# A change to a kernel

A Trainium2 kernel in raw Bass. Each change is traced through the code before it is run; then its result is given, and at the end why.

## The inputs

From the reference program:

~~~python
kernel_name = 'mk_xattn_seq_d1_seqx_r4_954da3'
~~~

The reference program's inputs, by name, type and shape:

~~~text
x: float32 [16, 112, 1024]
ctx_4096: float32 [16, 375, 1024]
L0_xattn_Wq: float32 [1024, 1024]
L0_xattn_Aq: float32 [1024, 16]
L0_xattn_Bq: float32 [16, 1024]
L0_xattn_Wk: float32 [1024, 256]
L0_xattn_Ak: float32 [1024, 16]
L0_xattn_Bk: float32 [16, 256]
L0_xattn_Wv: float32 [1024, 256]
L0_xattn_Av: float32 [1024, 16]
L0_xattn_Bv: float32 [16, 256]
L0_xattn_Wo: float32 [1024, 1024]
L0_xattn_Ao: float32 [1024, 16]
L0_xattn_Bo: float32 [16, 1024]
~~~

## The kernel

This version passes the check below. Parts that the changes do not touch are left out, as marked.

~~~python
from contextlib import ExitStack
import concourse.bass as bass
from concourse import mybir
ALU = mybir.AluOpType
ACT = mybir.ActivationFunctionType
AX = mybir.AxisListType
F32 = mybir.dt.float32
F32R = mybir.dt.float32r
B, NQ, H = 16, 112, 1024
NT = 375
NH, NKV, HD = 32, 8, 32
R = 16
LORA = 32.0 / 16.0
P = 128
KC = H // P
HALVES = 2
JH = NKV // HALVES
RH = NH // NKV
QH = RH * NQ
KVW = NKV * HD
TC = 3
TR = NT // TC
NTE = NT + 1
QG = 4
GROUPS = B // QG
SM = 1.0 / float(HD) ** 0.5
ROWS = B * NQ
OT = ROWS // P
BANK = 512
WBLK = H
assert TR * TC == NT and QH <= BANK and OT * P == ROWS and GROUPS * QG == B
STK = 3 * HD
NS = TC * JH
NN = JH * RH
STM = STK + 1
NAT = 0
STB = 2
TURN = 3
# ... lines 39 to 52 stand in the diff
COST = {"S": QH, "P": 4 * QH, "D": 4 * QH, "N": NTE, "M": 2 * NQ, "V": 3 * KVW, "T": 2 * NT, "K": 3 * NTE,
        "W": 2 * BANK, "O": 6 * BANK}
LAG = 2
OLAG = 4
def half_order(h, has):
    dense = []
    if h == 0:
        for k in range(KC):
            dense += [("V", t, k) for t in range(TC) if "V" in has]
            dense += [("T", k - LAG, 0)] if "T" in has and k >= LAG else []
    if h == 1:
        for k in range(KC):
            dense += [("K", 0, k)] if "K" in has else []
            dense += [("T", KC - LAG + k // 2, 0)] if "T" in has and k % 2 == 0 and k // 2 < LAG else []
        dense += [("K", 1, k) for k in range(KC) if "K" in has]
    for name, first in (("W0", 0), ("W1", 4), ("W2", 8)):
        if name in has:
# ... lines 70 to 76 stand in the diff
    for piece in dense:
        while plan and plan[0][2] * total <= at:
            order.append((plan[0][0], plan[0][1], 0))
            at += COST.get(plan.pop(0)[0], 0)
        order.append(piece)
        at += COST[piece[0]]
    order += [(kind, i, 0) for kind, i, _ in plan]
    assert "K" not in has or order.index(("K", 0, KC - 1)) < order.index(("E0", 0, 0))
    return order + [("E", 0, 0)]
def score_bank(i):
    return DEN if i in S_IN_DEN else STB
def at_least(eng, sem, n):
    if not isinstance(n, int) or n > 0:
        eng.wait_ge(sem, n)
def xattn_kernel(nc, x, ctxt, Wq, Aq, Bq, Wk, Ak, Bk, Wv, Av, Bv, Wo, Ao, Bo, out):
    stack = ExitStack()
    with stack:
# ... lines 94 to 101 left out
        def place(name, shape, dt, at):
            n = 4
            for s in shape[1:]:
                n *= s
            return nc.alloc_sbuf_tensor_at(name, shape, dt, offset=at), at + (n + 31) // 32 * 32
        r_small = region(512 + 128 + 128 + 2 * NQ * 4 + 512)
# ... lines 108 to 110 left out
        r_ct = region(2 * KC * QG * NQ * 4)
        r_cin = region(TC * H * 4)
        r_ks = region(2 * NKV * NTE * 4)
        r_v = region(2 * TC * KVW * 4)
        r_x = region(QG * H * 4 + 2 * QG * QH * 4)
        at = r_small
        ident, at = place("ident", [P, P], F32, at)
        ones, at = place("ones", [TR, HD], F32, at)
        maxima, at = place("maxima", [NQ, HALVES, JH * RH], F32, at)
        neg_max, at = place("neg_max", [JH * RH, HALVES, NQ], F32R, at)
        a_in, at = place("a_in", [P, KC, R], F32, at)
        a_dup, at = place("a_dup", [P, KC, 4, 32], F32, r_ab)
        b_in, at = place("b_in", [P, H], F32, at)
        wq_hi, at = place("wq_hi", [P, KC, H], F32R, r_w)
        wq_lo, at = place("wq_lo", [P, KC, H], F32R, at)
        at = r_w
        qst = [None, None]
        for par in range(2):
# ... lines 129 to 135 stand in the diff
        assert at <= r_kv
        wk_hi, at = place("wk_hi", [P, KC, KVW], F32R, r_kv)
        wk_lo, at = place("wk_lo", [P, KC, KVW], F32R, at)
        wv_hi, at = place("wv_hi", [P, KC, KVW], F32R, at)
        wv_lo, at = place("wv_lo", [P, KC, KVW], F32R, at)
        xt_hi, at = place("xt_hi", [P, KC, QG * NQ], F32R, r_ct)
        xt_lo, at = place("xt_lo", [P, KC, QG * NQ], F32R, at)
        ct_hi, at = place("ct_hi", [P, KC, NTE], F32R, r_ct)
        ct_lo, at = place("ct_lo", [P, KC, NTE], F32R, r_ct + KC * QG * NQ * 4)
        ctx_in, at = place("ctx_in", [TR, TC, H], F32, r_cin)
        wo_hi, at = place("wo_hi", [P, KC, H], F32R, r_kv)
        wo_lo, at = place("wo_lo", [P, KC, H], F32R, r_ct)
        assert at <= r_ks
        kst, v_sb = [None, None], [None, None]
        at = r_ks
        for par in range(2):
            kst[par], at = place(f"k_stack{par}", [P, NKV, NTE], F32R, at)
        at = r_v
        for par in range(2):
            v_sb[par], at = place(f"v{par}", [TR, TC, KVW], F32, at)
        x_in, at = place("x_in", [NQ, QG, H], F32, r_x)
        qev_hi, at = place("q_out_hi", [P, QG, RH, NQ], F32R, at)
        qev_lo, at = place("q_out_lo", [P, QG, RH, NQ], F32R, at)
        def staging(tag, at):
            raw = [None, None]
            wsum = [None, None]
            for par in range(2):
                raw[par], at = place(f"w_raw{tag}{par}", [P, WBLK], F32, at)
                wsum[par], at = place(f"w_sum{tag}{par}", [P, WBLK], F32, at)
            a_st, at = place(f"a_stack{tag}", [P, KC, P], F32R, at)
            b_st, at = place(f"b_stack{tag}", [P, H], F32R, at)
            return raw, wsum, a_st, b_st, at
        raw1, wsum1, ast1, bst1, at = staging("_qkv", r_ks)
# ... lines 169 to 184 stand in the diff
        ident_set = sem("ident_set")
        ones_row = sem("ones_row")
        ab_in = sem("ab_in")
        raw_in = [sem("raw_in0"), sem("raw_in1")]
        a_placed_pad = sem("a_pads")
        a_placed = sem("a_placed")
        a_turned = sem("a_turned")
# ... lines 192 to 216 left out
        q_in = [[sem(f"q_in{h}{par}") for par in range(2)] for h in range(HALVES)]
        nat_done = sem("nat_done")
        max_done = sem("max_done")
        m_turned = sem("m_turned")
        m_neg = sem("m_neg")
        m_in = [sem("m_in0"), sem("m_in1")]
        st_done = sem("st_done")
        exp_done = sem("exp_done")
# ... lines 225 to 235 stand in the diff
        o_added = sem("o_added")
        out_stored = [sem("out_stored0"), sem("out_stored1")]
        block = stack.enter_context(nc.Block())
        x_rows = x.rearrange("b q n -> (b q) n")
        out_rows = out.rearrange("b q n -> (b q) n")
        def ct_bank(b, k):
            return NAT + k % 2 if isinstance(b, int) and b == 0 else TURN
        def q_bank(g, c):
            first = isinstance(g, int) and g == 0 and c in (2, 3)
            return CTX + c % 2 if first else DENSE + c % 2
        def natural(w):
            return w.rearrange("(k p) n -> k p n", p=P)
        W_ALL = [
# ... lines 249 to 253 left out
        AB_LOADS = [16 * 5, 16 * 10, 16 * 15, 16 * (15 + NKV + 4)]
        RAW_LOADS = []
        for g in range(FIRST_BLOCK[4]):
            before = RAW_LOADS[g - 2] if g >= 2 else 0
            RAW_LOADS.append(before + 16 * (JH if g >= QKV_BLOCKS else 1))
# ... lines 259 to 262 left out
        def wait_lo(eng, g):
            eng.wait_ge(w_lo[lo_by_pool(g)], lo_count(g))
        def wait_qkv(eng):
            wait_lo(eng, QKV_BLOCKS - 1)
            wait_lo(eng, KC - 1)
        def w_block(w, n):
            if w == 0:
                return wq_hi[:, n, :], wq_lo[:, n, :]
            if w == W_O:
                return wo_hi[:, n, :], wo_lo[:, n, :]
# ... lines 273 to 289 stand in the diff
                W, A, Bm, width = W_ALL[w]
                if w:
                    sp.wait_ge(a_placed, w)
                    sp.wait_ge(b_lo, w)
                if w == W_O:
                    heads = A.rearrange("(g r d) e -> g d r e", g=NKV, r=RH)
                    for g in range(NKV):
                        half, j = g // JH, g % JH
                        sp.dma_start(a_in[j * HD:(j + 1) * HD, half * RH:(half + 1) * RH, :], heads[g]
                                     ).then_inc(ab_in, 16)
                else:
                    sp.dma_start(a_in[:, :, :], A.rearrange("(k p) r -> p k r", p=P)).then_inc(ab_in, 16)
                for quad in range(4):
                    sp.dma_start(b_in[32 * quad:32 * quad + R, 0:width], Bm).then_inc(ab_in, 16)
            def load_raw(w, n):
                W = W_ALL[w][0]
                g = FIRST_BLOCK[w] + n
                raw = raw2 if w == W_O else raw1
                if g >= 2:
                    sp.wait_ge(w_summed, g - 1)
                if w == W_O:
                    half, r = n // RH, n % RH
                    for j in range(JH):
                        row = ((half * JH + j) * RH + r) * HD
                        sp.dma_start(raw[g % 2][j * HD:(j + 1) * HD, :], W[row:row + HD, :]).then_inc(raw_in[g % 2], 16)
                elif w == 0:
                    sp.dma_start(raw[g % 2][:, :], W[n * P:(n + 1) * P, :]).then_inc(raw_in[g % 2], 16)
                else:
                    sp.dma_start(raw[g % 2][:, :].rearrange("p (k n) -> p k n", k=4),
                                 W[n * 4 * P:(n + 1) * 4 * P, :].rearrange("(k p) n -> p k n", p=P)
                                 ).then_inc(raw_in[g % 2], 16)
            def load_x(g):
                sp.dma_start(x_in[:, :, :], x[bass.ds(g * QG, QG), :, :].rearrange("b q n -> q b n")
                             ).then_inc(x_loaded, 16)
            def load_ctx(b):
                sp.dma_start(ctx_in[:, :, :],
                             ctxt[bass.ds(b, 1), :, :].rearrange("b (t p) n -> p (b t) n", p=TR)
                             ).then_inc(ctx_loaded, 16)
            sp.wait_ge(zeroed, 1)
# ... lines 329 to 337 left out
            def store_q(g, half):
                sp.wait_ge(q_lo_set, g * 2 * RH + (half + 1) * RH)
                for hl, t in ((0, qev_hi), (1, qev_lo)):
                    sp.dma_start(q_scr[hl, bass.ds(g * QG, QG), half, :, :].rearrange("b p n -> p b n"),
                                 t[:, :, :, :].bitcast(F32).rearrange("p b r q -> p b (r q)")
                                 ).then_inc(q_stored, 16)
            def next_x(g):
                sp.wait_ge(xt_turned, (g + 1) * KC)
# ... lines 346 to 354 left out
            with sp.Fori(1, GROUPS - 1) as g:
# ... lines 356 to 360 left out
            def load_q(pair, off, h):
                b = 2 * pair + off
                for n, hl in enumerate((0, 1, 0)):
                    sp.dma_start(qst[off % 2][32 * n:32 * n + HD, h * JH:(h + 1) * JH, :].bitcast(F32),
                                 q_scr[hl, bass.ds(b, 1), h, :, :].rearrange("b (j d) n -> d (b j) n", d=HD)
                                 ).then_inc(q_in[h][off % 2], 16)
            sp.wait_ge(q_stored, GROUPS * HALVES * 32)
            sp.wait_ge(q_done, GROUPS * 2 * RH)
            for off in range(2):
                for h in range(HALVES):
                    load_q(0, off, h)
            def store_attn(b, h):
# ... lines 373 to 387 stand in the diff
            def store_tile(pair, par):
                t = 2 * pair + par
                sp.wait_ge(o_added, 2 * t + 2)
                sp.dma_start(out_rows[bass.ds(t * P, P), :], res[par][:, :]).then_inc(out_stored[par], 16)
            def step(pair, off, has):
                b = 2 * pair + off
                for h in range(HALVES):
                    if "W1" in has[h]:
# ... lines 396 to 405 stand in the diff
                        elif kind == "M":
                            sp.wait_ge(m_neg, 2 * (b + 1) + h + 1)
                            sp.dma_start(qst[(off + 1) % 2][STK:STM, h * JH:(h + 1) * JH, :].bitcast(F32)
                                         .rearrange("p j (r q) -> p (j r) q", r=RH),
                                         neg_max[:, h, :].bitcast(F32)).then_inc(m_in[h], 16)
                        elif kind == "W" and i + 1 in range(2, KC):
                            load_raw(W_O, i + 1)
                        elif kind == "E" and "Q" in has[h]:
                            sp.wait_ge(st_done, NS * (2 * b + h + 1))
                            load_q(pair, off + 2, h)
            def wo_factors():
                load_raw(W_O, 0)
                load_raw(W_O, 1)
            run_steps(sp, step, wo_factors)
            load_tile(0, 1, True)
# ... lines 421 to 430 stand in the diff
                sp.wait_ge(out_stored[par], 16 * (OT // 2))
        @block.gpsimd
        def _(pool):
            def pool_lo(w, n):
                g = FIRST_BLOCK[w] + n
                pool.wait_ge(w_hi, g + 1)
                hi, lo = w_block(w, n)
# ... lines 438 to 455 left out
            def step(pair, off, has):
                b = 2 * pair + off
                for h in range(HALVES):
                    n = 2 * b + h
                    for kind, i, k in half_order(h, has[h]):
                        if kind == "S" and i == 2 * JH - 1:
                            at_least(pool, den_done, n)
                            pool.wait_ge(exp_done, NS * n + 2 * JH)
                            pool.tensor_tensor(prob_sum[:, :, :], probs[:, 0, :, :], probs[:, 1, :, :], ALU.add
                                               ).then_inc(psum_added, 1)
                        elif kind == "S" and i == NS - 1:
                            pool.wait_ge(psum_added, 2 * n + 1)
                            pool.wait_ge(exp_done, NS * (n + 1))
                            pool.tensor_tensor(prob_sum[:, :, :], prob_sum[:, :, :], probs[:, 2, :, :], ALU.add
                                               ).then_inc(psum_added, 1)
                        elif kind == "W" and lo_by_pool(QKV_BLOCKS + i):
                            pool_lo(W_O, i)
            run_steps(pool, step, lambda: None)
        @block.tensor
        def _(pe):
# ... lines 476 to 480 left out
            def turn_a(w, bank):
# ... lines 482 to 484 left out
                for k in range(KC):
                    mm = pe.transpose(ps[:, bank + k // 4, (k % 4) * P:(k % 4 + 1) * P],
                                      a_dup[:, k, :, :].rearrange("p a r -> p (a r)"), ident[:, :])
                mm.then_inc(a_turned, 1)
            def fold(w, n, bank):
# ... lines 490 to 497 left out
                for m in range(2):
                    if width == H:
                        mm = pe.matmul(ps[:, bank + m, :], a_st[:, n, :], b_st[:, m * BANK:(m + 1) * BANK],
                                       start=True, stop=True)
                    else:
                        for k in range(2):
                            mm = pe.matmul(ps[:, bank + m, k * KVW:(k + 1) * KVW], a_st[:, 4 * n + 2 * m + k, :],
                                           b_st[:, 0:KVW], start=True, stop=True)
                mm.then_inc(folded, 1)
            def turn_x(g, k):
                if k == 0:
                    pe.wait_ge(x_loaded, 16 * g + 16)
                at_least(pe, xt_lo_set, g * KC + k - 1)
                for b in range(QG):
                    mm = pe.transpose(ps[:, NAT + k % 2, b * NQ:(b + 1) * NQ], x_in[:, b, k * P:(k + 1) * P],
                                      ident[0:NQ, 0:NQ])
                mm.then_inc(xt_turned, 1)
            def q_piece(g, c, k):
                cols = slice(c * P, (c + 1) * P)
                return mm3(ps[:, q_bank(g, c), 0:QG * NQ], wq_hi[:, k, cols], wq_lo[:, k, cols],
                           xt_hi[:, k, :], xt_lo[:, k, :], k == 0, k == KC - 1)
            def q_chunk(g, c):
                if c >= 1:
                    pe.wait_ge(q_lo_set, g * 2 * RH + c - 1)
                for k in range(KC):
# ... lines 523 to 525 left out
                    if c == 2 * RH - 1:
                        if k == KC - 1:
                            mm.then_inc(q_done, 1)
                        if isinstance(g, int) and g == GROUPS - 1:
# ... lines 530 to 534 left out
            def turn_ctx(b, k):
# ... lines 536 to 538 left out
                if bank != TURN:
                    at_least(pe, ct_lo_set, k - 1)
                elif k == 0:
                    pe.wait_ge(k_lo_set, NKV * b)
                else:
                    pe.wait_ge(ct_lo_set, b * KC + k)
                for t in range(TC):
                    mm = pe.transpose(ps[:, bank, t * TR:(t + 1) * TR], ctx_in[:, t, k * P:(k + 1) * P],
# ... lines 547 to 573 left out
            with pe.Fori(1, GROUPS - 1) as g:
# ... lines 575 to 582 left out
            def step(pair, off, has):
                b = 2 * pair + off
                cur, nxt = off % 2, (off + 1) % 2
                for h in range(HALVES):
                    n = 2 * b + h
                    m = 2 * (b + 1) + h
                    for kind, i, k in half_order(h, has[h]):
                        if kind == "V":
                            if k == 0 and i == 0:
                                at_least(pe, k_lo_set, NKV * (b + 1) + JH)
                            dst = ps[0:TR, VA + i // 2, (i % 2) * KVW:(i % 2 + 1) * KVW]
                            rows = slice(i * TR, (i + 1) * TR)
# ... lines 595 to 602 left out
                        elif kind == "T":
                            turn_ctx(b + 2, i)
                        elif kind == "K":
                            if k == 0:
                                at_least(pe, v_set, 2 * (b + 1) + 2)
# ... lines 608 to 611 left out
                            cols = slice(i * P, (i + 1) * P)
                            mm = mm3(ps[:, (VA, TURN)[i], 0:NTE], wk_hi[:, k, cols], wk_lo[:, k, cols],
                                     ct_hi[:, k, :], ct_lo[:, k, :], k == 0, k == KC - 1)
                            if k == KC - 1:
                                mm.then_inc(k_done, 1)
                        elif kind == "S":
                            if i == 0:
                                pe.wait_ge(m_in[h], 16 * (b + 1))
                            same = [s for s in range(i) if score_bank(s) == score_bank(i)]
# ... lines 621 to 627 stand in the diff
                                pe.wait_ge(a_lo, W_O + 1)
                            g, c = h * JH + i % JH, i // JH
                            pe.matmul(ps[0:TR, score_bank(i), 0:QH], kst[cur][0:STM, g, c * TR:(c + 1) * TR],
                                      qst[cur][0:STM, g, :], start=True, stop=True).then_inc(st_done, 1)
                        elif kind == "N":
                            if i == 0:
                                pe.wait_ge(q_in[h][nxt], 48 * (pair + (off + 1) // 2 + 1))
                                pe.wait_ge(k_lo_set, JH * (m + 1))
                                at_least(pe, m_neg, m)
                            at_least(pe, max_done, NN * m + i - 1)
                            g, rr = h * JH + i // RH, i % RH
                            mm = pe.matmul(ps[0:NQ, NAT + i % 2, 0:NTE], qst[nxt][0:STK, g, rr * NQ:(rr + 1) * NQ],
                                           kst[nxt][0:STK, g, :], start=True, stop=True)
                            mm.then_inc(nat_done, 1)
                        elif kind == "M":
                            pe.wait_ge(max_done, NN * (m + 1))
                            pe.transpose(ps[0:JH * RH, NAT, 0:NQ], maxima[:, h, :], ident[0:NQ, 0:NQ]
                                         ).then_inc(m_turned, 1)
                        elif kind == "P":
                            pe.wait_ge(exp_done, NS * n + JH * (i + 1))
                            if i == 0:
                                at_least(pe, attn_set, n)
                                pe.wait_ge(v_set, 2 * (b + 1))
                            for j in range(JH):
                                g = h * JH + j
                                mm = pe.matmul(ps[HD * j:HD * (j + 1), CTX, 0:QH],
                                               v_sb[cur][:, i, g * HD:(g + 1) * HD], probs[:, i, j, :],
                                               start=(i == 0), stop=(i == TC - 1))
                            mm.then_inc(pv_done, 1)
                        elif kind == "D":
                            denominators(n - 1)
                        elif kind == "W":
                            if i == 0:
                                pe.wait_ge(v_set, 2 * B)
                            fold(W_O, i, FOLD_O)
                        elif kind == "O":
                            if i == 0:
                                pe.wait_ge(at_lo_set, 1)
                                pe.wait_ge(m_neg, 2 * B)
# ... lines 667 to 669 left out
            def o_piece(par, m, k, bank):
                cols = slice(m * BANK, (m + 1) * BANK)
                return mm3(ps[:, bank + m, :], at_hi[par][:, k, :], at_lo[par][:, k, :],
                           wo_hi[:, k, cols], wo_lo[:, k, cols], k == 0, k == KC - 1)
            def denominators(n):
                pe.wait_ge(psum_added, 2 * n + 2)
                for j in range(JH):
                    mm = pe.matmul(ps[HD * j:HD * (j + 1), DEN, 0:QH], ones[:, :], prob_sum[:, j, :],
                                   start=True, stop=True)
                mm.then_inc(den_done, 1)
            def wo_factors():
                turn_a(W_O, CTX)
            run_steps(pe, step, wo_factors)
            denominators(2 * B - 1)
            def tile(pair, par):
                t = 2 * pair + par
                pe.wait_ge(at_lo_set, t + 1)
                for m in range(2):
                    at_least(pe, o_added, 2 * t + m - 1)
# ... lines 689 to 693 left out
            with pe.Fori(1, OT // 2) as pair:
# ... lines 695 to 697 left out
        def _(act):
            def ab_hi(w, bank):
# ... lines 700 to 702 left out
                at_least(act, folded, FIRST_BLOCK[w])
                act.activation(b_st[:, 0:width], b_in[:, 0:width], ACT.Copy).then_inc(b_hi, 1)
                act.wait_ge(a_turned, w + 1)
                act.activation(a_st[:, :, :].rearrange("p k n -> p (k n)"),
                               ps[:, bank:bank + 2, :].rearrange("p a n -> p (a n)"), ACT.Copy, scale=LORA
                               ).then_inc(a_hi, 1)
            def block_hi(w, n):
# ... lines 710 to 712 left out
                act.activation(hi, (wsum2 if w == W_O else wsum1)[g % 2][:, :], ACT.Copy).then_inc(w_hi, 1)
            def x_hi(g, k):
                act.wait_ge(xt_turned, g * KC + k + 1)
                act.activation(xt_hi[:, k, :], ps[:, NAT + k % 2, 0:QG * NQ], ACT.Copy).then_inc(xt_hi_set, 1)
            def q_hi(g, c):
                if c % RH == 0:
                    at_least(act, q_stored, 32 * (2 * g + c // RH))
                act.wait_ge(q_done, g * 2 * RH + c + 1)
                act.activation(qev_hi[:, :, c % RH, :],
                               ps[:, q_bank(g, c), 0:QG * NQ].rearrange("p (b q) -> p b q", b=QG), ACT.Copy
                               ).then_inc(q_hi_set, 1)
            def ctx_hi(b, k):
                act.wait_ge(ct_turned, b * KC + k + 1)
                act.activation(ct_hi[:, k, 0:NT], ps[:, ct_bank(b, k), 0:NT], ACT.Copy).then_inc(ct_hi_set, 1)
            def k_hi(b, par, half, j):
                act.wait_ge(k_done, 2 * b + half + 1)
                at_least(act, st_done, NS * (2 * (b - 2) + half + 1))
                for quad in range(2):
                    op = act.activation(kst[par][HD * quad:HD * (quad + 1), half * JH + j, :],
                                        ps[HD * j:HD * (j + 1), (VA, TURN)[half], 0:NTE], ACT.Copy)
# ... lines 733 to 751 left out
            with act.Fori(1, GROUPS - 1) as g:
# ... lines 753 to 762 left out
            def step(pair, off, has):
                b = 2 * pair + off
                cur, nxt = off % 2, (off + 1) % 2
                for h in range(HALVES):
                    n = 2 * b + h
                    m = 2 * (b + 1) + h
                    for kind, i, k in half_order(h, has[h]):
                        if kind == "V" and k == KC - 1 and i >= 1:
                            act.wait_ge(v_done, 2 * (b + 1) + i)
                            wide = 2 * KVW if i == 1 else KVW
                            c0 = 0 if i == 1 else 2
                            act.activation(v_sb[nxt][:, c0:i + 1, :].rearrange("p c n -> p (c n)"),
                                           ps[0:TR, VA + i // 2, 0:wide], ACT.Copy).then_inc(v_set, 1)
                        elif kind == "T":
                            ctx_hi(b + 2, i)
                        elif kind == "E0":
                            k_hi(b + 2, cur, 0, i)
                        elif kind == "E1":
                            k_hi(b + 1, nxt, 1, i)
                        elif kind == "S":
                            c, j = i // JH, i % JH
                            act.wait_ge(st_done, NS * n + i + 1)
                            at_least(act, pv_done, 3 * n + c - 2)
# ... lines 786 to 791 stand in the diff
                            act.activation(neg_max[:, h, :], ps[0:JH * RH, NAT, 0:NQ], ACT.Copy, scale=-1.0
                                           ).then_inc(m_neg, 1)
                        elif kind == "W":
# ... lines 795 to 810 stand in the diff
        @block.vector
        def _(dve):
            dve.memset(a_dup[:, :, :, :].rearrange("p k a r -> p (k a r)"), 0.0).then_inc(a_placed_pad, 1)
            dve.wait_ge(a_placed_pad, 1)
            def ab_place(w):
                dve.wait_ge(ab_in, AB_LOADS[w])
                at_least(dve, a_turned, w)
                for quad in range(4):
                    op = dve.tensor_copy(a_dup[:, :, quad, 0:R], a_in[:, :, :])
                op.then_inc(a_placed, 1)
            def ab_lo(w, bank):
# ... lines 822 to 827 left out
                for quad in (1, 3):
                    rows = slice(32 * quad, 32 * quad + 32)
                    st = a_st[rows, :, :].rearrange("p k n -> p (k n)")
                    op = dve.scalar_tensor_tensor(out=st, in0=ps[rows, bank:bank + 2, :].rearrange("p a n -> p (a n)"),
                                                  scalar=LORA, in1=st, op0=ALU.mult, op1=ALU.subtract)
                op.then_inc(a_lo, 1)
            def block_sum(w, n, bank):
# ... lines 835 to 840 left out
                if w == 0:
                    for m in range(2):
                        cols = slice(m * BANK, (m + 1) * BANK)
                        op = dve.tensor_tensor(
                            wsum[g % 2][:, cols].rearrange("p (r j d) -> p j r d", r=RH, j=JH),
                            ps[:, bank + m, :].rearrange("p (j r d) -> p j r d", j=JH, r=RH),
                            raw[g % 2][:, cols].rearrange("p (j r d) -> p j r d", j=JH, r=RH), ALU.add)
                else:
                    op = dve.tensor_tensor(wsum[g % 2][:, :], ps[:, bank:bank + 2, :].rearrange("p a n -> p (a n)"),
# ... lines 850 to 859 left out
            def x_lo(g, k):
                dve.wait_ge(xt_hi_set, g * KC + k + 1)
                dve.tensor_tensor(xt_lo[:, k, :], ps[:, NAT + k % 2, 0:QG * NQ], xt_hi[:, k, :], ALU.subtract
                                  ).then_inc(xt_lo_set, 1)
            def q_lo(g, c):
                dve.wait_ge(q_hi_set, g * 2 * RH + c + 1)
                dve.tensor_tensor(qev_lo[:, :, c % RH, :],
                                  ps[:, q_bank(g, c), 0:QG * NQ].rearrange("p (b q) -> p b q", b=QG),
                                  qev_hi[:, :, c % RH, :], ALU.subtract).then_inc(q_lo_set, 1)
            def ctx_lo(b, k):
                dve.wait_ge(ct_hi_set, b * KC + k + 1)
                dve.tensor_tensor(ct_lo[:, k, 0:NT], ps[:, ct_bank(b, k), 0:NT], ct_hi[:, k, 0:NT], ALU.subtract
                                  ).then_inc(ct_lo_set, 1)
            def k_lo(b, par, half, j):
                dve.wait_ge(k_hi_set, NKV * b + half * JH + j + 1)
                dve.tensor_tensor(kst[par][2 * HD:3 * HD, half * JH + j, :],
                                  ps[HD * j:HD * (j + 1), (VA, TURN)[half], 0:NTE],
                                  kst[par][0:HD, half * JH + j, :], ALU.subtract).then_inc(k_lo_set, 1)
# ... lines 878 to 904 left out
            with dve.Fori(1, GROUPS - 1) as g:
                for c in range(2 * RH - 1):
                    q_lo(g, c)
                for k in range(KC):
                    x_lo(g + 1, k)
                q_lo(g, 2 * RH - 1)
            for c in range(2 * RH - 1):
                q_lo(GROUPS - 1, c)
            for k in range(KC):
# ... lines 914 to 930 stand in the diff
                for h in range(HALVES):
                    n = 2 * b + h
                    m = 2 * (b + 1) + h
                    for kind, i, k in half_order(h, has[h]):
                        if kind == "T":
                            ctx_lo(b + 2, i)
                        elif kind == "E0":
                            k_lo(b + 2, cur, 0, i)
                        elif kind == "E1":
                            k_lo(b + 1, (off + 1) % 2, 1, i)
                        elif kind == "N":
# ... lines 942 to 959 stand in the diff
                                  ).then_inc(at_lo_set, 1)
            def add_residual(pair, par):
                t = 2 * pair + par
                dve.wait_ge(res_in[par], 16 * (pair + 1))
                for m in range(2):
                    dve.wait_ge(o_done, 2 * t + m + 1)
                    part = res[par][:, m * BANK:(m + 1) * BANK]
                    bank = NAT if isinstance(pair, int) and t == 0 else DENSE
                    dve.tensor_tensor(part, ps[:, bank + m, :], part, ALU.add).then_inc(o_added, 1)
# ... lines 969 to 984 stand in the diff
                add_residual(OT // 2 - 1, par)
_INS = ['x', 'ctx_4096', 'L0_xattn_Wq', 'L0_xattn_Aq', 'L0_xattn_Bq', 'L0_xattn_Wk', 'L0_xattn_Ak', 'L0_xattn_Bk',
        'L0_xattn_Wv', 'L0_xattn_Av', 'L0_xattn_Bv', 'L0_xattn_Wo', 'L0_xattn_Ao', 'L0_xattn_Bo']
_OUTS = [((B, NQ, H), 'float32')]
def kernel(**inputs):
    import numpy as _np
    import concourse.bacc as _bacc
# ... lines 992 to 995 left out
    for name in _INS:
        a = _np.ascontiguousarray(inputs[name])
        arrays[f"in_{name}_dram"] = a
        args.append(nc.dram_tensor(f"in_{name}_dram", a.shape, _mybir.dt.from_np(a.dtype), kind="ExternalInput").ap())
    for i, (shape, dtype) in enumerate(_OUTS):
        dt = _mybir.dt.from_np(_np.dtype(dtype))
        args.append(nc.dram_tensor(f"out_{i}_dram", shape, dt, kind="ExternalOutput").ap())
# ... lines 1003 to 1005 left out
~~~

## The check

Each version is built for the chip and then run in the instruction-level simulator with its race detector on. The run must end, and the outputs must be finite and agree with the reference within bounds. A version can fail by a data race, a semaphore race, a deadlock, NaN or inf, wrong values, a read of memory that it has not written, or a refusal by the build. The simulator fills memory that was never written with NaN and refuses most reads of bytes that still belong to an earlier tile.

## Change 1, to the kernel above

~~~diff
--- before.py
+++ after.py
@@ -39,14 +39,14 @@
 VA, VB = 4, 5
 CTX = 6
 DEN = 7
-S_IN_DEN = (5, 7, 9, 11)
+S_IN_DEN = (3, 5, 7, 9, 11)
 FOLD = 2
 FOLD_O = 4
 DENSE = 4
 PLAN = sorted(
     [("S", i, 0.01 + 0.07 * i) for i in range(TC * JH)]
-    + [("P", 0, 0.38), ("P", 1, 0.60), ("P", 2, 0.94), ("D", 0, 0.05)]
-    + [("R", 0, 0.09), ("R", 1, 0.15), ("R", 2, 0.21), ("R", 3, 0.27), ("A", 0, 0.34)]
+    + [("P", 0, 0.31), ("P", 1, 0.59), ("P", 2, 0.94), ("A", 0, 0.04), ("D", 0, 0.05)]
+    + [("G1", 0, 0.20), ("G2", 0, 0.45), ("G3", 0, 0.50)]
     + [("N", i, 0.03 + 0.052 * i) for i in range(JH * RH)] + [("M", 0, 0.90)]
     + [("E0", j, 0.62 + 0.08 * j) for j in range(JH)] + [("E1", j, 0.03 + 0.06 * j) for j in range(JH)],
     key=lambda item: item[2])
@@ -70,7 +70,7 @@
             for n in range(first, first + 4):
                 dense += [("W", n, 0)] if n < KC else []
                 dense += [("O", n - OLAG, 0)] if OLAG <= n < KC + OLAG else []
-    need = {"S": "A", "P": "A", "D": "D", "R": "D", "A": "D", "N": "N", "M": "N", "E0": "K", "E1": "E1"}
+    need = {"S": "A", "P": "A", "D": "D", "A": "D", "G1": "G", "G2": "G", "G3": "G", "N": "N", "M": "N", "E0": "K", "E1": "E1"}
     plan = [item for item in PLAN if need[item[0]] in has]
     order, at = [], 0
     total = sum(COST.get(piece[0], 0) for piece in dense + plan)
@@ -129,7 +129,8 @@
             qst[par], at = place(f"q_stack{par}", [P, NKV, QH], F32R, at)
         probs, at = place("probs", [TR, TC, JH, QH], F32, at)
         prob_sum, at = place("prob_sum", [TR, JH, QH], F32, at)
-        inv_den, at = place("inv_den", [P, QH], F32, at)
+        den_sb, at = place("denominators", [P, QH], F32, at)
+        den_rows, at = place("den_rows", [NH, NQ], F32, at)
         attn = [None, None]
         for h in range(HALVES):
             attn[h], at = place(f"attn{h}", [P, RH, NQ], F32, at)
@@ -169,16 +170,19 @@
         assert at <= r_x
         raw2, wsum2, ast2, bst2, at = staging("_o", r_x)
         assert at <= top[0]
-        at_raw, at_hi, at_lo, res = [None, None], [None, None], [None, None], [None, None]
+        at_raw, at_hi, at_lo, inv, res = ([None, None] for _ in range(5))
         for par in range(2):
             at = r_w + par * NKV * QH * 4
             at_raw[par], at = place(f"attn_rows{par}", [P, KC, P], F32, at)
             at_hi[par], at = place(f"attn_hi{par}", [P, KC, P], F32R, at)
             at_lo[par], at = place(f"attn_lo{par}", [P, KC, P], F32R, at)
             res[par], at = place(f"residual{par}", [P, H], F32, r_ks + par * NKV * NTE * 4)
+            inv[par], at = place(f"inv_tile{par}", [P, KC, P], F32, at)
         ps = stack.enter_context(nc.psum_tensor("ps", [P, 8, BANK], F32))
         q_scr = nc.dram_tensor("q_scratch", [2, B, HALVES, P, QH], F32, kind="Internal").ap()
         at_scr = nc.dram_tensor("attn_scratch", [P, KC, ROWS], F32, kind="Internal").ap()
+        den_scr = nc.dram_tensor("den_scratch", [NH, ROWS], F32, kind="Internal").ap()
+        inv_scr = nc.dram_tensor("inv_scratch", [NH, ROWS], F32, kind="Internal").ap()
         def sem(name):
             return stack.enter_context(nc.semaphore(name))
         zeroed = sem("zeroed")
@@ -225,11 +229,17 @@
         pv_done = sem("pv_done")
         psum_added = sem("prob_sums")
         den_done = sem("den_done")
+        den_copied = sem("den_copied")
+        den_stored = sem("den_stored")
+        den_in = sem("den_in")
         inv_set = sem("inv_set")
+        inv_stored = sem("inv_stored")
         attn_set = sem("attn_set")
         attn_stored = [sem("attn_stored0"), sem("attn_stored1")]
         at_in = [sem("at_in0"), sem("at_in1")]
         res_in = [sem("res_in0"), sem("res_in1")]
+        inv_in = [sem("inv_in0"), sem("inv_in1")]
+        at_normal = sem("at_normal")
         at_hi_set = sem("at_hi_set")
         at_lo_set = sem("at_lo_set")
         o_done = sem("o_done")
@@ -273,17 +283,28 @@
             hi, lo = (wk_hi, wk_lo) if w == 1 else (wv_hi, wv_lo)
             return (t[:, 4 * n:4 * n + 4, :].rearrange("p k n -> p (k n)") for t in (hi, lo))
         def run_steps(eng, step, wo_factors):
-            full = ({"A", "D", "V", "T", "N", "Q", "E1"}, {"A", "D", "T", "K", "C", "N", "Q"})
+            full = ({"A", "D", "V", "T", "N", "Q", "E1"}, {"A", "D", "G", "T", "K", "C", "N", "Q"})
             step(-1, 0, (set(), {"K", "C"}))
             step(-1, 1, ({"V", "T", "N", "E1"}, {"T", "K", "C", "N"}))
             wo_factors()
-            step(0, 0, (full[0] - {"D"}, full[1]))
+            step(0, 0, (full[0] - {"D"}, full[1] - {"G"}))
             with eng.Fori(0, (B - 4) // 2) as pair:
                 step(pair, 1, full)
                 step(pair, 2, full)
             step(B // 2 - 2, 1, (full[0], full[1] - {"C"}))
-            step(B // 2 - 1, 0, ({"A", "D", "V", "N", "E1"}, {"A", "D", "N", "W0"}))
-            step(B // 2 - 1, 1, ({"A", "D", "W1"}, {"A", "D", "W2"}))
+            step(B // 2 - 1, 0, ({"A", "D", "V", "N", "E1"}, {"A", "D", "G", "N", "W0"}))
+            step(B // 2 - 1, 1, ({"A", "D", "W1"}, {"A", "D", "G", "W2"}))
+        def store_den(eng, n, b, h):
+            eng.wait_ge(den_copied, n + 1)
+            eng.dma_start(den_scr[h * NN:(h + 1) * NN, bass.ds(b * NQ, NQ)].rearrange("(j r) q -> j r q", j=JH),
+                          den_sb[0:P:HD, :].rearrange("j (r q) -> j r q", r=RH)).then_inc(den_stored, 16)
+        def load_den(eng, b):
+            eng.wait_ge(den_stored, 16 * (2 * b + 2))
+            at_least(eng, inv_stored, 16 * b)
+            eng.dma_start(den_rows[:, :], den_scr[:, bass.ds(b * NQ, NQ)]).then_inc(den_in, 16)
+        def store_inv(eng, b):
+            eng.wait_ge(inv_set, b + 1)
+            eng.dma_start(inv_scr[:, bass.ds(b * NQ, NQ)], den_rows[:, :]).then_inc(inv_stored, 16)
         @block.sync
         def _(sp):
             def load_ab(w):
@@ -373,15 +394,24 @@
                 sp.wait_ge(attn_set, 2 * b + h + 1)
                 sp.dma_start(at_scr[:, h * RH:(h + 1) * RH, bass.ds(b * NQ, NQ)], attn[h][:, :, :]
                              ).then_inc(attn_stored[h], 16)
+            def load_inv(t, par):
+                heads = inv_scr.rearrange("(h j r) n -> j h r n", h=HALVES, j=JH)
+                for j in range(JH):
+                    for h in range(HALVES):
+                        sp.dma_start(inv[par][j * HD:(j + 1) * HD, h * RH:(h + 1) * RH, :],
+                                     heads[j, h, :, bass.ds(t * P, P)].partition_broadcast(HD)
+                                     ).then_inc(inv_in[par], 16)
             def load_tile(pair, par, first=False):
                 t = 2 * pair + par
                 if first:
                     sp.wait_ge(st_done, 2 * NS * (B - 1 + par))
                     for h in range(HALVES):
                         sp.wait_ge(attn_stored[h], 16 * 3)
+                    sp.wait_ge(inv_stored, 16 * 3)
                 else:
                     sp.wait_ge(at_lo_set, t - 1)
                 sp.dma_start(at_raw[par][:, :, :], at_scr[:, :, bass.ds(t * P, P)]).then_inc(at_in[par], 16)
+                load_inv(t, par)
                 if not first:
                     sp.wait_ge(out_stored[par], 16 * pair)
                 sp.dma_start(res[par][:, :], x_rows[bass.ds(t * P, P), :]).then_inc(res_in[par], 16)
@@ -396,10 +426,13 @@
                         load_tile(0, 0, True)
                     for kind, i, k in half_order(h, has[h]):
                         if kind == "A":
-                            if h == 0:
-                                store_attn(b - 1, 1)
-                            else:
-                                store_attn(b, 0)
+                            store_attn(b - 1 + h, 1 - h)
+                        elif kind == "D":
+                            store_den(sp, 2 * b + h - 1, b - 1 + h, 1 - h)
+                        elif kind == "G1":
+                            load_den(sp, b - 1)
+                        elif kind == "G3":
+                            store_inv(sp, b - 1)
                         elif kind == "K" and i == 1 and k == 0 and "C" in has[h]:
                             sp.wait_ge(ct_turned, (b + 3) * KC)
                             load_ctx(b + 3)
@@ -421,10 +454,16 @@
             store_attn(B - 1, 1)
             for h in range(HALVES):
                 sp.wait_ge(attn_stored[h], 16 * B)
-            with sp.Fori(0, OT // 2 - 1) as pair:
+            sp.wait_ge(inv_stored, 16 * (B - 1))
+            with sp.Fori(0, OT // 2 - 2) as pair:
                 for par in range(2):
                     store_tile(pair, par)
                     load_tile(pair + 1, par)
+            for par in range(2):
+                store_tile(OT // 2 - 2, par)
+                if par == 1:
+                    sp.wait_ge(inv_stored, 16 * B)
+                load_tile(OT // 2 - 1, par)
             for par in range(2):
                 store_tile(OT // 2 - 1, par)
             for par in range(2):
@@ -621,7 +660,7 @@
                             if i == 0:
                                 at_least(pe, exp_done, NS * n - 1)
                             elif i == S_IN_DEN[0]:
-                                at_least(pe, inv_set, RH * n)
+                                at_least(pe, den_copied, n)
                             else:
                                 pe.wait_ge(exp_done, NS * n + same[-1] + 1)
                             if i == S_IN_DEN[0] and isinstance(n, int) and n == 0:
@@ -786,6 +825,8 @@
                             at_least(act, psum_added, 2 * n - (1 if c < 2 else 0))
                             act.activation(probs[:, c, j, :], ps[0:TR, score_bank(i), 0:QH], ACT.Exp, scale=SM
                                            ).then_inc(exp_done, 1)
+                        elif kind == "D":
+                            copy_den(n - 1)
                         elif kind == "M":
                             act.wait_ge(m_turned, m + 1)
                             at_least(act, m_in[h], 16 * (b + 1))
@@ -795,16 +836,24 @@
                             block_hi(W_O, i)
                         elif kind == "O" and i == 0:
                             split(0, 0)
+            def copy_den(n):
+                act.wait_ge(den_done, n + 1)
+                at_least(act, den_stored, 16 * n)
+                act.activation(den_sb[:, :], ps[:, DEN, 0:QH], ACT.Copy).then_inc(den_copied, 1)
             def split(pair, par):
                 t = 2 * pair + par
-                act.wait_ge(at_in[par], 16 * (pair + 1))
+                act.wait_ge(at_normal, t + 1)
                 at_least(act, o_done, 2 * (t - 1))
                 act.activation(at_hi[par][:, :, :], at_raw[par][:, :, :], ACT.Copy).then_inc(at_hi_set, 1)
             def wo_factors():
                 act.wait_ge(q_stored, GROUPS * HALVES * 32)
                 ab_hi(W_O, CTX)
             run_steps(act, step, wo_factors)
+            copy_den(2 * B - 1)
+            store_den(act, 2 * B - 1, B - 1, 1)
             split(0, 1)
+            load_den(act, B - 1)
+            store_inv(act, B - 1)
             with act.Fori(1, OT // 2) as pair:
                 split(pair, 0)
                 split(pair, 1)
@@ -914,17 +963,14 @@
                 ctx_lo(0, k)
             q_lo(GROUPS - 1, 2 * RH - 1)
             ab_place(W_O)
-            def invert(n, r):
-                if r == 0:
-                    dve.wait_ge(den_done, n + 1)
-                cols = slice(r * NQ, (r + 1) * NQ)
-                dve.reciprocal(inv_den[:, cols], ps[:, DEN, cols]).then_inc(inv_set, 1)
-            def normalise(b, n, h):
-                dve.wait_ge(inv_set, RH * (n + 1))
-                dve.wait_ge(pv_done, 3 * (n + 1))
+            def invert(b):
+                dve.wait_ge(den_in, 16 * (b + 1))
+                dve.reciprocal(den_rows[:, :], den_rows[:, :]).then_inc(inv_set, 1)
+            def copy_attn(b, n, h):
+                dve.wait_ge(pv_done, TC * (n + 1))
                 at_least(dve, attn_stored[h], 16 * b)
-                dve.tensor_tensor(attn[h][:, :, :].rearrange("p r q -> p (r q)"), ps[:, CTX, 0:QH], inv_den[:, :],
-                                  ALU.mult).then_inc(attn_set, 1)
+                dve.tensor_copy(attn[h][:, :, :].rearrange("p r q -> p (r q)"), ps[:, CTX, 0:QH]
+                                ).then_inc(attn_set, 1)
             def step(pair, off, has):
                 b = 2 * pair + off
                 cur = off % 2
@@ -942,18 +988,21 @@
                             dve.wait_ge(nat_done, NN * m + i + 1)
                             dve.tensor_reduce(maxima[:, h, i:i + 1], ps[0:NQ, NAT + i % 2, 0:NT], AX.X,
                                               ALU.max).then_inc(max_done, 1)
-                        elif kind == "R":
-                            invert(n - 1, i)
+                        elif kind == "G2":
+                            invert(b - 1)
                         elif kind == "A":
-                            if h == 0:
-                                normalise(b - 1, n - 1, 1)
-                            else:
-                                normalise(b, n - 1, 0)
+                            copy_attn(b - 1 + h, n - 1, 1 - h)
                         elif kind == "W":
                             block_sum(W_O, i, FOLD_O)
                             block_lo(W_O, i)
                         elif kind == "O" and i == 0:
+                            normalise(0, 0)
                             split(0, 0)
+            def normalise(pair, par):
+                dve.wait_ge(at_in[par], 16 * (pair + 1))
+                dve.wait_ge(inv_in[par], 16 * NKV * (pair + 1))
+                dve.tensor_tensor(at_raw[par][:, :, :], at_raw[par][:, :, :], inv[par][:, :, :], ALU.mult
+                                  ).then_inc(at_normal, 1)
             def split(pair, par):
                 dve.wait_ge(at_hi_set, 2 * pair + par + 1)
                 dve.tensor_tensor(at_lo[par][:, :, :], at_raw[par][:, :, :], at_hi[par][:, :, :], ALU.subtract
@@ -969,16 +1018,17 @@
             def wo_factors():
                 ab_lo(W_O, CTX)
             run_steps(dve, step, wo_factors)
-            for r in range(RH):
-                invert(2 * B - 1, r)
-            normalise(B - 1, 2 * B - 1, 1)
+            copy_attn(B - 1, 2 * B - 1, 1)
+            normalise(0, 1)
             split(0, 1)
-            add_residual(0, 0)
-            split(1, 0)
-            add_residual(0, 1)
-            split(1, 1)
+            invert(B - 1)
+            for par in range(2):
+                normalise(1, par)
+                add_residual(0, par)
+                split(1, par)
             with dve.Fori(1, OT // 2 - 1) as pair:
                 for par in range(2):
+                    normalise(pair + 1, par)
                     add_residual(pair, par)
                     split(pair + 1, par)
             for par in range(2):
~~~

### Trace

1. Hunks in order.
 - `S_IN_DEN` gains 3. `PLAN` drops R, moves A to 0.04 and P to 0.31 and 0.59, and adds G1, G2, G3. `need` follows.
 - SBUF: `inv_den` becomes `den_sb` and `den_rows`. `inv[par]` sits after `res[par]`. DRAM gains `den_scr` and `inv_scr`.
 - Semaphores added: `den_copied`, `den_stored`, `den_in`, `inv_stored`, `inv_in`, `at_normal`.
 - `run_steps` gains "G". Helpers `store_den`, `load_den`, `store_inv` are new.
 - SP: `load_inv`, a longer `load_tile`, D/G1/G3 branches, and a tail loop with its last pair peeled.
 - PE: the first score in DEN waits on `den_copied`.
 - ACT: `copy_den`, `split` waits on `at_normal`, and a tail.
 - DVE: `invert(b)`, `copy_attn`, `normalise(pair, par)`, and a reordered tail.

2. Space. In the `r_w` overlay: qst 2 × 14336 = 28672, probs 21504, prob_sum 7168, den_sb 1792, den_rows 448, attn 2 × 1792 = 3584; total 63168. The wq pair in the same region takes 65536, so this is below it. `res[par]` plus `inv[par]` is 4096 + 4096 = 8192, inside one k_stack of 12032. Tile buffers take 12288 of a 14336-byte qst.

3. Does bank DEN stay exclusive with score 3 added? `denominators(n-1)` waits `psum_added` 2n, and Pool's second add waits `exp_done` 12n, so the scores of half n-1 have been read. `copy_den(n-1)` waits `den_done` n and gives `den_copied` n. Score 3 of half n waits `at_least(pe, den_copied, n)`. Score 5 then waits `exp_done` 12n+4. For n = 0 the `a_lo` wait stands at score 3, still ahead of P0 (0.22 against 0.31). Closed.

4. Can `den_stored` be met by the wrong increments? At G1 of step b, `load_den(b-1)` waits 16·2b while store number 2b may already be in flight. That store waits `den_copied` 2b+1, whose `copy_den(2b)` first waited `den_stored` 16·2b. Hence stores 0 to 2b-1 were complete before it was issued. The last store, n = 31, goes out on ACT after `copy_den(31)` waited 16·31. The Trainium skill's DMA page warns of two DMAs in flight sharing a semaphore; here they are serialized. Closed.

5. `den_rows` reuse: `load_den(b)` waits `inv_stored` 16b, `invert(b)` waits `den_in` 16(b+1), and `store_inv(b)` waits `inv_set` b+1. Trips: step 1 handles batch 0, step 13 batch 12, step 15 batch 14, and the ACT tail batch 15. Each is reached once. Closed.

6. Indices. `store_den` writes rows h·16 + j·4 + r, and `load_inv` reads "(h j r)" into partitions j·32 and column block h·4+r, the layout that `store_attn` uses for `attn_scr`. Eight DMAs per tile give 128, equal to `16 * NKV`. DMA reads of partitions 0, 32, 64, 96 step through dim 0. The reciprocal covers [32,112], all loaded.

7. Could the first tile be loaded too early? `load_tile(0, 0, True)` waits `st_done` 2·12·15 = 360, so all scores of batch 14 are out of kst[0] and qst[0]. Tile 0 holds batches 0 and 1, tile 1 batches 1 and 2; `inv_stored` 48 covers batch 2. At the other end, tile 12 (rows 1536 to 1663) needs batch 14, covered by 16·15, and tile 13 needs batch 15, covered by 16·16. Closed.

8. Middle halves on SP. G3 waits for DVE's G2, which waits `den_in` from SP's earlier G1; D on SP waits for ACT at the same place in the shared order. Each wait looks back in one common order, so no cycle arises there.

9. The tail, DVE side, after `invert(B - 1)`:
 `normalise(1, par)`, then `add_residual(0, par)`, then `split(1, par)`.
 With par = 0, `normalise(1, 0)` waits `at_in[0]` at 16·2 = 32 and `inv_in[0]` at 16·8·2 = 256.
 Which instruction supplies those? `at_in` is incremented only in `load_tile`. `load_tile(0, 0, True)` brings `at_in[0]` to 16 and `inv_in[0]` to 128. The rest needs `load_tile(1, 0)`.

10. The tail, SP side. After `load_tile(0, 1, True)` come `store_attn(B - 1, 1)`, the attention and `inv_stored` waits, and the Fori. Trip pair = 0, par = 0 runs `store_tile(0, 0)` and only then `load_tile(1, 0)`. `store_tile(0, 0)` waits `o_added` ≥ 2·0+2 = 2.

11. Who raises `o_added`? Only `add_residual`, twice per tile. `add_residual(0, 0)` is the first, and DVE's program has it after `normalise(1, 0)`. The skill's PSUM page states that VectorE's queue is strict FIFO, so it cannot pass the blocked multiply. At this point `o_added` is 0, `at_in[0]` 16, `inv_in[0]` 128.

12. Does any printed line break the cycle? The removed tail had `add_residual(0, 0)` before `split(1, 0)`, and DVE then waited for nothing from `load_tile(1, 0)` before adding. Now `normalise` takes the `at_in` wait and stands ahead of the add. The SP lines from `load_tile(0, 1, True)` through the Fori are contiguous in code and diff, so no prefetch of tile 2 hides there. In the steps the only tile load printed is `load_tile(0, 0, True)`, and `load_tile` is local to SP. The DVE Fori repeats the same order for later pairs, which are never reached.

13. Is the tail reached? DVE's `normalise(0, 1)` gets tile 1 from SP, ACT's `split(0, 1)` gives `at_hi_set` 2, and `invert(15)` gets `den_in` from ACT's `load_den`. All of these are satisfied, so DVE arrives at `normalise(1, 0)`.

14. Weighing. Steps 3 to 8 close the likely races and value slips. The cycle of steps 9 to 11 holds on every schedule: DVE waits for tile 2's load, SP waits for tile 0's sum, and DVE would compute that sum only afterwards. The forecast is a hang at the start of the output tail.

Verdict before the run: it deadlocks (chance of passing: 3 in 100).

### Result

The version deadlocked.

~~~text
DeadlockException: Deadlock detected!
simulate(): machine quiescent with 40 timeline(s) still parked — deadlock:
  core 0 I-4263: parked on SemWait { wait: SyncWait { sync_type: semaphore, id: 168, ant_name: Some("o_added"), wait_mode: sem_ge_imm, wait_value: Some(1), wait_reg: None }, receive_overhead_ns: 29 }
  core 0 I-4280: parked on DeviceAc
~~~

## Trying a fix

Steps 9 to 11 found this cycle. The printed `o_added` wait for 1 fits PE's `tile(0, 1)`, `2 * t + m - 1` with t=1, m=0; SP's wants 2. The second entry is cut. Adding before `normalise` breaks it; the Fori repeats the slip.

~~~diff
--- before.py
+++ after.py
@@ -1024,11 +1024,11 @@
             invert(B - 1)
             for par in range(2):
+                add_residual(0, par)
                 normalise(1, par)
-                add_residual(0, par)
                 split(1, par)
             with dve.Fori(1, OT // 2 - 1) as pair:
                 for par in range(2):
+                    add_residual(pair, par)
                     normalise(pair + 1, par)
-                    add_residual(pair, par)
                     split(pair + 1, par)
             for par in range(2):
~~~

`add_residual(0, 0)` needs only tile 0's products and residual, so `o_added` reaches 2, SP stores tile 0 and loads tile 2, and `normalise(1, 0)` gets its 32 and 256. Each later tile follows the same order, up to tile 13 behind `inv_stored` 256. No count or buffer changes. The remaining risk is a value error or race in the tail that the hang hid, such as the late `inv_scr` store beside earlier tile reads, whose columns are disjoint. Chance of passing: 88 in 100.

The patched version passed the check.

The run confirms that the two swaps together, in the tail and in the `Fori`, end the hang, and that the tail the hang had hidden passes the check; the patched version was not run on a chip. The patch cures the fault. It gives up only the multiply of a later tile ahead of the earlier tile's add. The `Fori` swap was not tested apart from the tail's.

## Why change 1 failed

The rule is in-order issue plus the code's semaphore arithmetic: the Trainium skill's page "PSUM — Partial Sum Buffer" gives VectorE a strict FIFO queue. Before the change each tile's add stood ahead of everything on that engine that needed the load which SP issues only after that tile's store. A chip would hang as well (not run): the hang-debugging page lists unsatisfiable semaphore waits as a cause.

The trace in hindsight. The forecast was right, and steps 9 to 11 decided it. Step 6 writes `attn_scr` where the code's name is `at_scr`, a slip without effect.

The parked wait that the message names is a consequence of the cycle that the trace did not list. Its value fits PE's `tile(0, 1)`, but that call stands in left-out lines, so the match is inferred. The patched version ran through to the end and passed with the code of steps 3 to 8 unchanged, which agrees with them.

To carry over. When a new stage that waits on a load is put ahead of an existing consumer on an in-order engine, check whether that load's issue itself waits, directly or through other waits such as a store's, on the consumer now standing behind.
